# A change to a kernel

A Trainium2 kernel in raw Bass. Each change is traced through the code before it is run; then its result is given, and at the end why.

## The inputs

From the reference program:

~~~python
kernel_name = 'mk_decoder_postln_d1_seqx_r8_7a4528'
~~~

The reference program's inputs, by name, type and shape:

~~~text
x: float32 [4, 256, 512]
ctx_4096: float32 [4, 1601, 512]
L0_attn_wq: float32 [512, 6144]
L0_attn_wkv: float32 [512, 8256]
L0_attn_wo: float32 [4096, 512]
L0_xattn_Wq: float32 [512, 512]
L0_xattn_bq: float32 [512]
L0_xattn_Wk: float32 [512, 512]
L0_xattn_bk: float32 [512]
L0_ffn_w_gate: float32 [256, 512]
L0_ffn_s_wgate: float32 [256]
L0_ffn_w_up: float32 [256, 512]
L0_ffn_s_wup: float32 [256]
L0_ffn_w_down: float32 [512, 256]
L0_ffn_s_wdown: float32 [512]
L0_ffn_inv_gate: float32 [512]
L0_ffn_inv_up: float32 [512]
L0_ffn_inv_inter: float32 [256]
~~~

## The kernel

This version passes the check below. Parts that the changes do not touch are left out, as marked.

~~~python
from contextlib import ExitStack
import concourse.bass as bass
from concourse import mybir
ALU = mybir.AluOpType
ACT = mybir.ActivationFunctionType
F32 = mybir.dt.float32
F32R = mybir.dt.float32r
BF16 = mybir.dt.bfloat16
I32 = mybir.dt.int32
AX_X = mybir.AxisListType.X
P = 128
B, S, D = 4, 256, 512
# ... lines 13 to 27 left out
FNT = 13
# ... lines 29 to 58 left out
FFN_PIECES = 6
# ... lines 60 to 74 left out
def build(nc, x_rows, x_cols, w_stream, xa_wq, xa_wk, xa_bq, xa_bk, f_cols, f_rows, ffn_w, ffn_rows, ident_in, out):
    ctx = ExitStack()
    with ctx:
# ... lines 78 to 259 left out
        def landed_count(b, k):
            slot = k % RAW
            ffn = pieces_in(FNT + FFN_PIECES, slot) - pieces_in(FNT, slot)
            if type(b) is int and b == 0 and k < FNT:
                ffn = 0
            return 16 * pieces_in(PER_B, slot) * b + 16 * ((W_PIECES + FT_PIECES) // RAW + ffn + k // RAW + 1)
# ... lines 266 to 277 left out
        def _(sp):
# ... lines 279 to 302 left out
            def context(b, last):
# ... lines 304 to 310 left out
                for k in range(FNT if last else PER_B):
# ... lines 312 to 320 left out
                    elif first and k < FNT + RAW:
                        sp.wait_ge(w_lo, N2 + FNT - FFN_PIECES + last_of(FNT + FFN_PIECES, k % RAW) - FNT + 1)
                    elif k >= RAW:
# ... lines 324 to 337 left out
        def _(pool):
# ... lines 339 to 358 left out
            def smoothed(f, t):
# ... lines 360 to 363 left out
                elif type(f) is int and f == B - 1:
                    n, _, _ = g_use(f - 1, 4)
                    pool.wait_ge(g_mm, n + 1)
                elif type(f) is int and f == 0:
# ... lines 368 to 392 left out
        def _(act):
# ... lines 394 to 459 left out
                        first_columns(range(*early[s]), 0 if s < 12 else 12)
            with act.Fori(0, NG - 1) as g:
                group(g, False)
            group(NG - 1, True)
            def fetch(b, ks):
                for k in ks:
                    if k < FNT:
                        act.wait_ge(b_mm, B_USES * b + (2 * (k // DC) + 2))
                    elif k >= 16:
                        act.wait_ge(pv_x, PV_GROUPS * b + NT * (f_piece(k) // 4 + 1))
                    else:
                        act.wait_ge(b_mm, B_USES * b + 2 * FTC)
                    high2(f_dst(k), k % RAW, landed_count(b, k))
            def ffn_weights(a, z):
                for i in range(a, z):
                    slot = (FNT + i) % RAW
                    high2(ffn_dst(i), slot, 16 * ((W_PIECES + FT_PIECES) // RAW + (FNT + i) // RAW + 1))
            def transposed(f, t):
                for w in range(2):
                    n, _, g = g_use(f, 3 * t + w)
                    act.wait_ge(g_mm, n + 1)
                    nc.scalar.activation(qt8[:, w, :, :].rearrange("p c t -> p (c t)"), pj[g][:, :], ACT.Identity,
                                         bias=neg_magic).then_inc(g_free[g], 1)
            def transposed_inner(f, t):
                n, _, g = g_use(f, 6 + 2 * t)
                act.wait_ge(g_mm, n + 1)
                nc.scalar.activation(qit[:, :, :].rearrange("p c t -> p (c t)"), pj[g][:, 0:2 * P],
                                     ACT.Identity, bias=neg_magic).then_inc(g_free[g], 1)
            def exp_gate(f, t):
                act.wait_ge(gate_done, NT * f + (t + 1))
                nc.scalar.activation(silu[t], gate[t], ACT.Exp, scale=-1.0).then_inc(e_done, 1)
            def x1_high(b):
                for t in range(NT):
                    act.wait_ge(xq_mm, 4 * b + (t + 1))
                    nc.scalar.copy(x1t[:, 0, :, t * P:(t + 1) * P],
                                   ob[t][:, :].rearrange("p (c t) -> p c t", c=DC)).then_inc(x1t_hi, 1)
            def query_high(b, j):
                act.wait_ge(xq_mm, 4 * b + (3 + j))
                for o in range(2):
                    c = 2 * j + o
                    ins = nc.scalar.activation(qpt[:, 0, c, :], ob[j][:, o * S:(o + 1) * S], ACT.Identity,
                                               bias=qbias[:, c:c + 1])
                ins.then_inc(qp_hi, 1)
            def score_out(b, c, t):
                u = 2 * c + t
                w = min(FTW, CTX - c * FTW)
                if c == 0:
                    act.wait_ge(c_done, NT * b + (t + 1))
                act.wait_ge(b_mm, B_USES * b + (u + 1))
                nc.scalar.activation(xs[:, t, c * FTW:c * FTW + w], bx[u % 4][:, 0:w], ACT.Identity,
                                     bias=cb[:, t:t + 1]).then_inc(s_out, 1)
            def exp_scores(b, t):
                act.wait_ge(xb_done, NT * b + (t + 1))
                nc.scalar.activation(xs[:, t, 0:CTX], xs[:, t, 0:CTX], ACT.Exp, bias=xbias[:, t:t + 1],
                                     scale=XSCALE, accum_out=xsum[:, t:t + 1]).then_inc(x_exp, 1)
            def probs_high(b, k, tail):
                u = 2 * FTC + k
                w = P * (4 if tile_group(k, tail)[0] < PVG - 1 else 1)
                act.wait_ge(b_mm, B_USES * b + (u + 1))
                if not (type(b) is int and b == 0 and k < 2):
                    act.wait_ge(pv_x, PV_GROUPS * b + (k - 1))
                nc.scalar.copy(ptx[:, k % 2, 0, 0:w], bx[u % 4][:, 0:w]).then_inc(ptx_hi, 1)
            def x2_norm(b, t, tail=False):
                act.wait_ge(n_done, b + 1 + (t if tail else 0))
                nc.scalar.activation(x_bf[t], x2[:, t, :], ACT.Identity, bias=shift2[:, t:t + 1],
                                     scale=nt[:, B, 4, t:t + 1]).then_inc(xb_read, 1)
                act.wait_ge(xb_read, NT * b + (t + 1))
                nc.scalar.activation(x2[:, t, :], x2[:, t, :], ACT.Identity, bias=shift2[:, t:t + 1],
                                     scale=nt[:, B, 4, t:t + 1]).then_inc(x2_done, 1)
            def store(f):
                act.wait_ge(y_done, NT * f + NT)
                act.dma_start(out[f], acc[:, :, :].rearrange("p (b t) d -> p b t d", b=B)[:, f])\
                   .then_inc(out_done, 16)
            def round_(b, attend, ahead, ffn):
                f = b - 1
                start = type(b) is int and b == 0
                if ahead:
                    x1_high(b + 1)
                if attend:
                    score_out(b, 1, 0)
# ... lines 540 to 555 stand in the diff
                    score_out(b, 3, 1)
                if ahead:
# ... lines 558 to 577 stand in the diff
                if ffn:
                    transposed_inner(f, 0)
                if attend:
                    if start:
                        ffn_weights(2, 4)
                    elif ahead:
                        fetch(b, range(13, 15))
                    probs_high(b, 3, not ahead)
                    if start:
                        ffn_weights(4, 6)
                    elif ahead:
                        fetch(b, range(15, 17))
                    probs_high(b, 4, not ahead)
                    if start:
                        fetch(b, range(13, 16))
                    elif ahead:
                        fetch(b, range(17, 19))
                    probs_high(b, 5, not ahead)
                if ffn:
                    transposed_inner(f, 1)
                if attend:
                    if start:
                        fetch(b, range(16, 19))
                    if ahead:
                        fetch(b, range(19, 21))
                    probs_high(b, 6, not ahead)
                    if ahead:
                        fetch(b, range(21, 23))
                    probs_high(b, 7, not ahead)
                    if ahead:
                        fetch(b, range(23, 29))
                        for t in range(NT):
                            score_out(b + 1, 0, t)
                        for t in range(NT):
# ... lines 612 to 618 stand in the diff
            first_columns(range(14, 16), 20)
            query_high(0, 0)
            query_high(0, 1)
            act.wait_ge(set_up, 2)
            for t in range(NT):
                score_out(0, 0, t)
            round_(0, True, True, False)
            with act.Fori(1, B - 1) as b:
                round_(b, True, True, True)
            round_(B - 1, True, False, True)
            round_(B, False, False, True)
        @block.vector
        def _(dve):
            dve.wait_ge(c_in, 16 * 3)
            for w, bias in enumerate((bkc, bqc)):
                for c in range(DC):
                    nc.vector.tensor_copy(bkb[:, w, c, :], bias[:, c:c + 1].to_broadcast([P, P])).then_inc(b_rep, 1)
            dve.wait_ge(mask_set, 2)
            for c in range(DC):
                dve.wait_ge(x_hi, c + 1)
                nc.vector.tensor_tensor(xt(1)[:, c, :], qkt[:, c // 2, c % 2, :], xt(0)[:, c, :].bitcast(F32),
                                        ALU.subtract).then_inc(x_lo, 1)
            for c in range(DC):
                dve.wait_ge(a_hi, c + 1)
                nc.vector.tensor_tensor(amat[:, 1, c, :], bank[2 + c][:, :], amat[:, 0, c, :].bitcast(F32),
                                        ALU.subtract).then_inc(a_out, 1)
            dve.wait_ge(a_mm, DC + 1)
            nc.vector.tensor_copy(u_row[:, :], bank[6][:, :]).then_inc(a_out, 1)
            dve.wait_ge(a_mm, DC + 2)
            nc.vector.tensor_copy(small[:, 40:45], bank[7][:, 0:DC + 1]).then_inc(a_out, 1)
            def group(g, last):
                plan = numbered(last)
                for s in range(SLOTS + 1):
                    if s > 0:
                        for k, e in plan[s - 1]:
                            if e[0] == "o":
                                dve.wait_ge(proj, IT_BLOCKS * g + (PRE_BLOCKS + k + 1))
                                if s == 25:
                                    dve.wait_ge(acc_in, 16)
                                nc.vector.tensor_tensor(acc[:, e[1], :], acc[:, e[1], :], pj[k % 2][:, :],
                                                        ALU.add).then_inc(acc_out, 1)
                    i = s - 3
                    if 0 <= i < UNITS:
                        h, b = i // B, i % B
                        dst = at[:, :, h, b * S:(b + 1) * S]
                        dve.wait_ge(at_hi, UNITS * g + (i + 1))
                        nc.vector.tensor_tensor(dst[:, 1, :], ob[i % 2][:, 0:S], dst[:, 0, :].bitcast(F32),
                                                ALU.subtract).then_inc(at_lo, 1)
                    i = s
                    if i < UNITS:
                        n = UNITS * g + (i + 1)
                        sck = sc[i % 2][:, 0:4 * P].rearrange("p (j k) -> p j k", k=2 * P)
                        dve.wait_ge(s_mm, n)
                        for a in (0, 2 * P):
                            ins = nc.vector.tensor_tensor(sc[i % 2][:, a:a + P], sc[i % 2][:, a:a + P], mask[:, :],
                                                          ALU.add)
                        ins.then_inc(masked, 1)
                        dve.wait_ge(masked, n)
                        nc.vector.reduce_max(nmax[:, i % 4, 0:1], sc[i % 2][:, 0:P], AX_X)
                        nc.vector.reduce_max(nmax[:, i % 4, 1:2], sc[i % 2][:, P:3 * P], AX_X).then_inc(maxed, 1)
                        dve.wait_ge(maxed, n)
                        nc.vector.tensor_scalar(nbias[:, i % 4, :], nmax[:, i % 4, :], -SCALE, None,
                                                ALU.mult).then_inc(biased, 1)
                        dve.wait_ge(exped, n)
                        nc.vector.reciprocal(rinv[:, i % 4, :], rsum[:, i % 4, :]).then_inc(inverted, 1)
                        dve.wait_ge(inverted, n)
                        for q in range(NT):
                            a, z = (0, P) if q == 0 else (P, 3 * P)
                            ins = nc.vector.tensor_scalar(prob[:, i % 4, a:z], prob[:, i % 4, a:z],
                                                          rinv[:, i % 4, q:q + 1], None, ALU.mult)
                        ins.then_inc(normed, 1)
                    if last and s == 18:
                        dve.wait_ge(acc_out, TT * (NG - 1) + 6)
                        first_norm(0)
                    if last and s == 19:
                        nc.vector.memset(neg_magic, -MAGIC).then_inc(set_up, 1)
                        nc.vector.memset(xs[:, :, CTX:SW], 0.0).then_inc(set_up, 1)
                        dve.wait_ge(acc_out, TT * NG)
            att, ffn_ = Chain(dve, a_step), Chain(dve, f_step)
            def measure(ch, place, t, src):
# ... lines 699 to 745 left out
            def quant_tile(f, t):
                for w in range(2):
                    dve.wait_ge(smooth, 2 * NT * f + (2 * t + w + 1))
                    q = quantise(ffn_, xq[:, w, :], col[:, 50:51], qsc[:, t, w, 0:1], qsc[:, t, w, 1:2])
                    if w == 0:
                        ffn_.step(q)
                q.then_inc(q_done, 1)
            def gate_up(f, t):
                n, _, g = g_use(f, 2 + 3 * t)
                dve.wait_ge(g_mm, n + 1)
                nc.vector.scalar_tensor_tensor(gate[t], pj[g][:, 0:FI], qsc[:, t, 0, 0:1], s_gu[:, 0, :], ALU.mult,
                                               ALU.mult).then_inc(gate_done, 1)
                nc.vector.scalar_tensor_tensor(up[t], pj[g][:, FI:2 * FI], qsc[:, t, 1, 0:1], s_gu[:, 1, :], ALU.mult,
                                               ALU.mult).then_inc(g_free[g], 1)
            def sigmoid(f, t):
                dve.wait_ge(e_done, NT * f + (t + 1))
                y = silu[t]
                ffn_.step(nc.vector.tensor_scalar(y, y, 1.0, None, ALU.add))
                ffn_.settle()
                ffn_.step(nc.vector.reciprocal(y, y))
# ... lines 766 to 797 left out
                spread(att, b, slice(0, NT))
                if b == 0:
                    for t, row in enumerate(rows):
                        att.step(norm(x1[:, t, :], row, b, t))
                for t, row in enumerate(rows):
                    norm(row, row, b, t).then_inc(x1_done, 1)
            def constants(b):
                if type(b) is int and b == 0:
                    att.settle()
                else:
                    dve.wait_ge(x1_rows, 16 * b)
                for t in range(NT):
                    att.step(nc.vector.scalar_tensor_tensor(junk[:, :], x1[:, t, :], 1.0, u_row[:, :], ALU.mult,
                                                            ALU.mult, accum_out=cb[:, t:t + 1]))
                    att.settle()
                for t in range(NT):
                    nc.vector.tensor_scalar(cb[:, t:t + 1], cb[:, t:t + 1], bqbk, None, ALU.add).then_inc(c_done, 1)
            def x1_low(b):
                for t in range(NT):
                    dve.wait_ge(x1t_hi, NT * b + (t + 1))
                    dst = x1t[:, :, :, t * P:(t + 1) * P]
                    nc.vector.tensor_tensor(dst[:, 1, :, :], ob[t][:, :].rearrange("p (c t) -> p c t", c=DC),
                                            dst[:, 0, :, :].bitcast(F32), ALU.subtract).then_inc(o_free[t], 1)
            def query_low(b, j):
                dve.wait_ge(qp_hi, 2 * b + (j + 1))
                for o in range(2):
                    c = 2 * j + o
                    ins = nc.vector.scalar_tensor_tensor(qpt[:, 1, c, :], ob[j][:, o * S:(o + 1) * S],
                                                         qbias[:, c:c + 1], qpt[:, 0, c, :].bitcast(F32),
                                                         ALU.add, ALU.subtract)
                    if o == 0:
                        att.step(ins)
                ins.then_inc(o_free[j], 1)
            def chunk_max(b, c, t):
                w = min(FTW, CTX - c * FTW)
                dve.wait_ge(s_out, 2 * FTC * b + (2 * c + t + 1))
                att.step(nc.vector.reduce_max(mx[:, t, c:c + 1], xs[:, t, c * FTW:c * FTW + w], AX_X))
            def row_max(t):
                att.settle()
                att.step(nc.vector.reduce_max(mxa[:, t:t + 1], mx[:, t, :], AX_X))
                att.settle()
                nc.vector.tensor_scalar(xbias[:, t:t + 1], mxa[:, t:t + 1], -XSCALE, None,
                                        ALU.mult).then_inc(xb_done, 1)
            def probs_low(b, k, tail):
                u = 2 * FTC + k
                w = P * (4 if tile_group(k, tail)[0] < PVG - 1 else 1)
                dve.wait_ge(ptx_hi, PV_GROUPS * b + (k + 1))
                nc.vector.tensor_tensor(ptx[:, k % 2, 1, 0:w], bx[u % 4][:, 0:w],
                                        ptx[:, k % 2, 0, 0:w].bitcast(F32), ALU.subtract).then_inc(ptx_lo, 1)
            def attended(b, t, tail):
                dve.wait_ge(x_exp, NT * b + (t + 1))
                att.step(nc.vector.reciprocal(xinv[:, t:t + 1], xsum[:, t:t + 1]))
                att.settle()
                ffn_.settle()
                dve.wait_ge(pv_x, PV_GROUPS * b + (PVG * (t + 1) if tail else PV_GROUPS - NT + t + 1))
                nc.vector.scalar_tensor_tensor(x2[:, t, :], ob[t][:, :], xinv[:, t:t + 1], acc[:, NT * b + t, :],
                                               ALU.mult, ALU.add).then_inc(o_free[t], 1)
                dve.wait_ge(o_free[t], o_count(b, 1 if tail else 3))
                measure(ffn_, B, t, x2[:, t, :])
            def x2_shift(a, z):
                nc.vector.scalar_tensor_tensor(shift2[:, a:z], mv[:, B, a:z, 0], -1.0, nt[:, B, 4, a:z],
                                               ALU.mult, ALU.mult).then_inc(n_done, 1)
            def y_norm(f, tail):
                for t in range(NT):
                    norm(acc[:, NT * f + t, :], y_rows(tail)[:, t, :], B, NT + t).then_inc(y_done, 1)
            A_PER, F_PER = 16, 63
            def round_(b, attend, ahead, ffn, a_base, f_base):
                f = b - 1
                att.start(a_base)
                ffn_.start(f_base)
                if type(b) is int and b == 0:
                    first_norm(2)
                if ffn and attend:
                    quant_tile(f, 0)
                if ahead:
                    x1_low(b + 1)
                if attend:
                    chunk_max(b, 0, 0)
                    chunk_max(b, 0, 1)
                    chunk_max(b, 1, 0)
# ... lines 878 to 890 stand in the diff
                        row_max(t)
# ... lines 892 to 898 stand in the diff
                if ffn:
                    quant_inner(f, 0)
                    gate_up(f, 1)
                if attend:
                    probs_low(b, 1, not ahead)
                if ahead:
                    query_low(b + 1, 1)
                if ffn:
                    sigmoid(f, 1)
                    inner_tile(f, 1)
                if attend:
                    probs_low(b, 2, not ahead)
                if attend:
                    probs_low(b, 3, not ahead)
                if ffn:
                    quant_inner(f, 1)
                if attend:
                    probs_low(b, 4, not ahead)
                if ffn:
                    residual_tile(f, 0, ahead)
                if ahead:
                    constants(b + 1)
                if attend:
                    probs_low(b, 5, not ahead)
                if ffn:
                    measure_y(f, 0, ahead)
                if attend and not ahead:
                    attended(b, 0, True)
                    spread(ffn_, B, slice(0, 1))
                    x2_shift(0, 1)
                if attend:
# ... lines 930 to 938 stand in the diff
                        spread(ffn_, B, slice(1, 2 * NT))
                        x2_shift(1, NT)
                    else:
                        attended(b, 0, False)
                        attended(b, 1, False)
                        spread(ffn_, B, slice(0, 2 * NT if ffn else NT))
# ... lines 945 to 951 stand in the diff
            att.start(0)
            group(NG - 1, True)
            x1_low(0)
            constants(0)
            query_low(0, 0)
            query_low(0, 1)
            first_norm(1)
            start = att.n
            round_(0, True, True, False, start, 0)
            a0, f0 = start + att.n, ffn_.n
            with dve.Fori(1, B - 1) as b:
                round_(b, True, True, True, A_PER * b + (a0 - A_PER), F_PER * b + (f0 - F_PER))
            assert (att.n, ffn_.n) == (A_PER, F_PER), (att.n, ffn_.n)
            round_(B - 1, True, False, True, a0 + 2 * A_PER, f0 + 2 * F_PER)
            f3 = f0 + 2 * F_PER + ffn_.n
            round_(B, False, False, True, 0, f3)
        @block.tensor
        def _(pe):
            def three(out_, lhs, rhs, steps, start=True, stop=True):
                n = len(steps) * 3
                k = 0
                for st in steps:
                    for a, b in ((0, 0), (0, 1), (1, 0)):
                        ins = nc.tensor.matmul(out_, lhs(a, st), rhs(b, st), start=start and k == 0,
                                               stop=stop and k == n - 1)
                        k += 1
                return ins
            wqn, wkn = v[:, 0:4, :], v[:, 4:8, :]
            for k in range(DC):
                pe.wait_ge(ab_in[k], 32)
                for c in range(DC):
                    ins = nc.tensor.matmul(bank[2 + c][:, :], wqn[:, k, c * P:(c + 1) * P], wkn[:, k, :],
                                           start=k == 0, stop=k == DC - 1)
                    if k == DC - 1:
                        ins.then_inc(a_mm, 1)
            pe.wait_ge(b_rep, 2 * DC)
            for k in range(DC):
                ins = nc.tensor.matmul(bank[6][:, :], bkb[:, 0, k, :], wqn[:, k, :], start=k == 0, stop=k == DC - 1)
            ins.then_inc(a_mm, 1)
            for c in range(DC):
                for k in range(DC):
                    nc.tensor.matmul(bank[7][:, c:c + 1], wkn[:, k, c * P:(c + 1) * P], bqc[:, k:k + 1],
                                     start=k == 0, stop=k == DC - 1)
            for k in range(DC):
                ins = nc.tensor.matmul(bank[7][:, DC:DC + 1], bkb[:, 1, k, :], bkc[:, k:k + 1],
                                       start=k == 0, stop=k == DC - 1)
            ins.then_inc(a_mm, 1)
            def project(e, out_):
                if e[0] == "qk":
                    h, j = e[1], e[2]
                    a = (j // 2) * HALF
                    return three(out_, lambda p_, c: qkw[:, p_, h % 2, j % 2, c * P:(c + 1) * P],
                                 lambda p_, c: xt(p_)[:, c, a:a + HALF], range(DC))
                if e[0] == "v":
                    return three(out_, lambda p_, c: xt(p_)[:, c, e[1] * P:(e[1] + 1) * P],
                                 lambda p_, c: wv(p_)[:, c, :], range(DC))
                return three(out_, lambda p_, h: at[:, p_, h, e[1] * P:(e[1] + 1) * P],
                             lambda p_, h: wo(p_)[:, h, :], range(HG))
            def free_count(n):
                return n
            pe.wait_ge(x_lo, DC)
            for k in range(PRE_BLOCKS):
                if k >= 2:
                    pe.wait_ge(qkv_out, k - 1)
                if k == 0:
                    pe.wait_ge(w_lo, 1)
                if k == 1:
                    pe.wait_ge(w_lo, 2)
                if k == 4:
                    pe.wait_ge(w_lo, 6)
                project(("qk", 0, k) if k < 4 else ("v", k - 4), pj[k % 2][:, :]).then_inc(proj, 1)
            pe.wait_ge(a_out, DC + 2)
            def group(g, last, first):
                plan = numbered(last)
                for s in range(SLOTS):
                    i = s - 2
                    if 0 <= i < UNITS:
                        n = UNITS * g
                        pe.wait_ge(normed, n + (i + 1))
                        if i >= 2 or not first:
# ... lines 1032 to 1047 left out
                    for k, e in plan[s]:
# ... lines 1049 to 1063 left out
                        elif e[0] == "v":
# ... lines 1065 to 1115 left out
            def scores(b, c, t):
# ... lines 1117 to 1123 left out
                elif not first:
# ... lines 1125 to 1179 left out
            def attend_rows(b, k, ahead):
# ... lines 1181 to 1187 left out
                elif t == 0:
# ... lines 1189 to 1194 left out
            def round_(b, attend, ahead, ffn):
                f = b - 1
                if attend:
# ... lines 1198 to 1203 left out
                if attend:
                    scores(b, 2, 0)
                    scores(b, 2, 1)
                if ffn:
# ... lines 1208 to 1210 left out
                if attend and not ahead:
                    scores(b, 3, 0)
                if ffn:
# ... lines 1214 to 1216 left out
                if attend:
                    scores(b, 3, 1)
                if ffn:
# ... lines 1220 to 1222 left out
                if attend:
                    transpose_p(b, 0, not ahead)
                if ffn:
                    products(f, 1)
                if attend:
# ... lines 1228 to 1230 left out
                for k in range(PV_GROUPS):
                    if ffn and k in rest:
                        rest[k]()
                    if attend:
# ... lines 1235 to 1302 left out
~~~

## The check

Each version is built for the chip and then run in the instruction-level simulator with its race detector on. The run must end, and the outputs must be finite and agree with the reference within bounds. A version can fail by a data race, a semaphore race, a deadlock, NaN or inf, wrong values, a read of memory that it has not written, or a refusal by the build. The simulator fills memory that was never written with NaN and refuses most reads of bytes that still belong to an earlier tile.

## Change 1, to the kernel above

~~~diff
--- before.py
+++ after.py
@@ -540,16 +540,16 @@
                     fetch(b, range(0, 2))
                     score_out(b, 1, 1)
                     score_out(b, 2, 0)
-                    fetch(b, range(2, 4))
+                    fetch(b, range(2, 5 if start else 4))
                     score_out(b, 2, 1)
                 if ffn:
                     transposed(f, 0)
                 if not attend:
                     x2_norm(f, 1, True)
                 if attend:
-                    fetch(b, range(4, 6))
+                    fetch(b, range(5, 8) if start else range(4, 6))
                     score_out(b, 3, 0)
-                    fetch(b, range(6, 7))
+                    fetch(b, range(8, 9) if start else range(6, 7))
                 if ffn:
                     exp_gate(f, 0)
                 if attend:
@@ -558,20 +558,23 @@
                     query_high(b + 1, 0)
                 if ffn:
                     transposed(f, 1)
+                if not attend:
+                    store(f - 1)
                 if attend:
                     exp_scores(b, 0)
-                    fetch(b, range(7, 8))
+                    fetch(b, range(9, 11) if start else range(7, 8))
                     exp_scores(b, 1)
-                    fetch(b, range(8, 9))
+                    if not start:
+                        fetch(b, range(8, 9))
                     probs_high(b, 0, not ahead)
-                    fetch(b, range(9, 10))
+                    fetch(b, range(11, 12) if start else range(9, 10))
                     probs_high(b, 1, not ahead)
                 if ahead:
                     query_high(b + 1, 1)
                 if ffn:
                     exp_gate(f, 1)
                 if attend:
-                    fetch(b, range(10, 13))
+                    fetch(b, range(12, 13) if start else range(10, 13))
                     if start:
                         ffn_weights(0, 2)
                     probs_high(b, 2, not ahead)
@@ -612,7 +615,7 @@
                             x2_norm(b, t)
                     else:
                         x2_norm(b, 0, True)
-                if ffn:
+                if ffn and (ahead or not attend):
                     store(f)
             first_columns(range(12, 14), 20)
             x1_high(0)
@@ -878,13 +881,18 @@
                     chunk_max(b, 1, 1)
                 if type(b) is int and b == 0:
                     first_norm(3)
-                if ffn:
+                if ffn and not attend:
+                    gate_up(f, 0)
+                    sigmoid(f, 0)
+                    quant_tile(f, 1)
+                    y_norm(f - 1, True)
+                elif ffn:
                     quant_tile(f, 1)
                 if attend:
                     chunk_max(b, 2, 0)
                     chunk_max(b, 2, 1)
-                if ffn:
-                    gate_up(f, 0)
+                    if ffn:
+                        gate_up(f, 0)
                 if attend:
                     for t in range(NT):
                         chunk_max(b, 3, t)
@@ -892,7 +900,8 @@
                 if ahead:
                     query_low(b + 1, 0)
                 if ffn:
-                    sigmoid(f, 0)
+                    if attend:
+                        sigmoid(f, 0)
                     inner_tile(f, 0)
                 if attend:
                     probs_low(b, 0, not ahead)
@@ -930,9 +939,11 @@
                     probs_low(b, 6, not ahead)
                 if ffn:
                     residual_tile(f, 1, ahead)
+                if attend:
+                    probs_low(b, 7, not ahead)
+                if ffn:
                     measure_y(f, 1, ahead)
                 if attend:
-                    probs_low(b, 7, not ahead)
                     if not ahead:
                         quant_tile(b, 0)
                         attended(b, 1, True)
@@ -945,7 +956,7 @@
                         x2_shift(0, NT)
                 else:
                     spread(ffn_, B, slice(NT, 2 * NT))
-                if ffn:
+                if ffn and (ahead or not attend):
                     y_norm(f, not ahead)
             with dve.Fori(0, NG - 1) as g:
                 group(g, False)
~~~

### Trace

1. Hunks in order.
 - ACT `round_`, start only: `fetch` ranges become 0-2, 2-5, 5-8, 8-9. Touches `f_dst(k)`, raw slots `k % RAW`, and waits on `b_mm` and the landed counts.
 - ACT: `store(f - 1)` is added after `transposed(f, 1)` when `not attend`. The start fetches become 9-11, 11-12, 12-13, and `fetch(b, range(8, 9))` stays only for non-start rounds.
 - ACT end of round: `store(f)` only if `ahead or not attend`.
 - DVE: in the final round `gate_up(f, 0)`, `sigmoid(f, 0)`, `quant_tile(f, 1)`, `y_norm(f - 1, True)` run early. Other rounds keep their order.
 - DVE: `sigmoid(f, 0)` at its old place only if `attend`.
 - DVE: `probs_low(b, 7)` moves ahead of `measure_y(f, 1)`.
 - DVE end: `y_norm(f, ...)` only if `ahead or not attend`.

2. Is every piece still fetched once, in order, in round 0? The new start list is 0,1 | 2,3,4 | 5,6,7 | 8 | 9,10 | 11 | 12, and the unchanged lines continue with 13-15, 16-18, then 19-20, 21-22, 23-28. Nothing is doubled or missing. For a loop round: 0-1, 2-3, 4-5, 6, 7, 8, 9, 10-12, then 13-28, as before. Slot numbers and `landed_count(0, k)` depend on k alone, so the sequence of waits on landed counts is the old one.

3. Do the early fetches overwrite columns that PE still reads? The gate is `act.wait_ge(b_mm, B_USES * b + (2 * (k // DC) + 2))`, with DC = 4 (D/P).
 - k=4..7 needs `b_mm` 4, k=8..11 needs 6, k=12 needs 8.
 - Each wait travels with its fetch, so the overwrite stays gated wherever the call sits.

4. Can ACT block itself? A `b_mm` wait must not need a `score_out` that ACT issues later.
 - k=4 now stands before `score_out(0, 2, 1)`. `score_out(0, 1, 1)` already waited for `b_mm` 4 and `score_out(0, 2, 0)` for 5. It passes without stalling.
 - k=5..7 stand after `score_out(0, 2, 1)`, which waited for 6. k=8 needs 6, also met.
 - k=9..11 follow `score_out(0, 3, 1)`, which waited for 8. k=12 needs 8, met.
 No PE progress is newly demanded.

5. Can a landed wait block? SP reuses a slot on `sp.wait_ge(w_lo, ...)`, a count of consumed low halves. The low halves follow ACT's high halves in the same order k. Piece 4 waits for an earlier occupant of its slot, whose high half ACT issued before. The printed lines show no SP wait on `s_out` or `x_exp` for these pieces. SP lines 304-320 and most of the Pool body are left out, so a dependence of Pool on a later ACT step cannot be checked; none is printed.

6. `y_done` and stores with B = 4. `round_(0)` has no ffn. Rounds 1 and 2 (the loop, `ahead`) run f=0 and f=1: y_norm gives `y_done` 2, 4; stores wait for 2, 4. Round 3 (attend, not ahead) has f=2: neither y_norm nor store. Round 4 has f=3: `y_norm(2, True)` gives 6, `store(2)` waits for NT*2+NT = 6; at the end `y_norm(3, True)` gives 8 and `store(3)` waits for 8. Four stores in all, the same `out_done` total. The index and `tail` argument of the moved norm equal the old ones: it was `y_norm(f, not ahead)` with f=2, tail True.

7. Does the deferred store make a cycle in round 4? ACT order: `transposed(3,0)`, `x2_norm(3,1,True)`, `exp_gate(3,0)`, `transposed(3,1)`, `store(2)`, `exp_gate(3,1)`. DVE order: `gate_up(3,0)`, `sigmoid(3,0)`, `quant_tile(3,1)`, `y_norm(2)`.
 - `gate_up(3,0)` waits for g use 2, the product after transpose uses 0 and 1. Those need `quant_tile(3,0)`, issued in round 3, and `transposed(3,0)`, ACT's first item.
 - `exp_gate(3,0)` needs `gate_done` 7, given by `gate_up(3,0)`.
 - `sigmoid(3,0)` needs `e_done` 7, given by `exp_gate(3,0)`.
 - `quant_tile(3,1)` needs `smooth`, which rests on `x2_norm(3,1)`, earlier on ACT.
 - `transposed(3,1)` needs uses 3 and 4, which follow `quant_tile(3,1)`.
 - `store(2)` needs `y_norm(2)`, which waits for no ACT item after the store.
 Could PE transpose tile 1 before product 0? The use numbers put 2 ahead of 3 and 4, and `products(f, 1)` comes later than both; the PE lines 1208-1222 are left out. By the numbering the chain is acyclic.

8. Does x2's norm lose an order? Formerly `x2_norm(3,1,True)` came after `store(2)`, hence after `y_done` 6. Now only `n_done` b+1+t = 5 holds it. `x2_shift` has incremented once in each of rounds 0, 1, 2 and twice in round 3, so 5 is the last, `x2_shift(1, NT)`. It follows `attended(3,1,True)`, the spread over slice 1 to 2*NT, and `residual_tile(2,1)` on DVE. ACT writes `x_bf[1]` and `x2[:, 1, :]`. Is `y_rows(True)` that memory? `attended` wrote `x2[:, t, :]` before `y_norm(2)` in the passing order too, and y would have been destroyed; so `y_rows` is not x2. No conflict there.

9. Do y rows and their statistics survive until the later `y_norm(2)`? It reads `nt[:, B, ..., NT + t]`, written by `spread(ffn_, B, slice(1, 2 * NT))` in round 3. The next spread over NT..2*NT is at the end of round 4. `residual_tile(3, ...)`, the next writer of y, follows on DVE. Newly in between are writes of `gate[0]`, `up[0]`, `silu[0]`, `xq`, `qsc` and ACT's `qt8`. The definition of `y_rows` is left out, so overlap with those cannot be tested; names and printed uses show none.
 The acc rows 4 and 5 (NT*2+t) are read only by `store(2)`, which waits for `y_done`. `attended(3, ...)` reads rows 6 and 7. `store(3)` reads f=3 rows only.

10. Same-engine visibility on DVE. The Trainium skill's VectorE page warns that a read right after a write on that engine can be stale without a semaphore. `y_norm(2)` reads statistics from round 3; `x2_shift(1, NT)`, `gate_up` and the semaphore-held `sigmoid` stand between, and `sigmoid` calls `ffn_.settle()` after its first step, covering all earlier ffn_ steps. That is at least as strong as before. `sigmoid`'s last result is read by `inner_tile`; quant_tile and y_norm now sit between, which only lengthens the gap, and any settle in `inner_tile` counts the running n.

11. Chain counts. `y_norm` increments `y_done`, not `f_step`, so omitting it in round 3 leaves `ffn_.n` unchanged. The loop body holds the same steps (only `probs_low(b, 7)`, which increments `ptx_lo`, swaps with `measure_y`), so the assert on `(A_PER, F_PER)` holds, and `f3` matches.

12. `probs_low(b, 7)` earlier: it waits for `ptx_hi` 8*b+8 from `probs_high(b, 7)`. ACT reaches that without `measure_y(f, 1)`: its nearby waits are `b_mm`, `pv_x` and landed counts. `residual_tile(f, 1)` still precedes it, as before. PE receives `ptx_lo` sooner, and `measure_y` still reads y after residual.

13. Weighing. The riskiest new access is `y_norm(2, True)` reading y rows in round 4 beside early ACT work; `n_done` 5 and DVE order close what is visible, and `act.wait_ge(y_done, NT * f + NT)` guards the store. Unseen are `y_rows`, the Pool waits and the PE order. No printed line shows a fault, so the forecast is that the outputs agree and the run ends.

Verdict before the run: it passes the check (chance of passing: 82 in 100).

### Result

The version passed the check.

## Why change 1 passed

A near version deadlocked:

~~~text
DeadlockException: Deadlock detected!
simulate(): machine quiescent with 25 timeline(s) still parked — deadlock:
  core 0 I-2270: parked on SemWait { wait: SyncWait { sync_type: semaphore, id: 171, ant_name: Some("y_done"), wait_mode: sem_ge_imm, wait_value: Some(6), wait_reg: None }, receive_overhead_ns: 4 }
  core 0 I-3879: parked on SemWait { wait: SyncWait { sync_type: semaphore, id: 169, ant_name: Some("e_done"), wait_mode: sem_ge_imm, wait_value: Some(7), wait_reg: None }, receive_overhead_ns: 7 }
[cut]
~~~

From that version to this one:

~~~diff
--- before.py
+++ after.py
@@ -547,5 +547,4 @@
                 if not attend:
                     x2_norm(f, 1, True)
-                    store(f - 1)
                 if attend:
                     fetch(b, range(5, 8) if start else range(4, 6))
@@ -560,4 +559,6 @@
                 if ffn:
                     transposed(f, 1)
+                if not attend:
+                    store(f - 1)
                 if attend:
                     exp_scores(b, 0)
~~~

In the last call, `round_(B, False, False, True)`, f is 3. ACT runs `exp_gate(f, 0)` and `transposed(f, 1)` before `store(f - 1)`. DVE runs `gate_up(f, 0)`, `sigmoid(f, 0)`, `quant_tile(f, 1)`, then `y_norm(f - 1, True)`. The place most easily broken is the store's position.

`store(2)` waits for `y_done` NT * 2 + NT = 6, and only the deferred `y_norm(2, True)` raises the count from 4 to 6. That norm stands behind `dve.wait_ge(e_done, NT * f + (t + 1))`, which is 7, raised by `exp_gate(3, 0)`.

In the near version `store(f - 1)` stood straight after `x2_norm(f, 1, True)`, before `exp_gate(f, 0)`. ACT waited for `y_done` 6 and DVE for `e_done` 7: exactly the two waits printed, I-2270 and I-3879. Neither could move; the other parked timelines are cut from the message.

With the store after `transposed(f, 1)`, the exponential is issued first and the cycle is gone. `transposed(3, 1)` ahead of the store is safe too: it needs `quant_tile(3, 1)`, which DVE issues before the norm.

The deciding rule comes from the code and the message: an in-order queue must not hold a wait ahead of the instruction that the other queue needs in order to satisfy it. On a chip this is not run.

The trace in hindsight. The forecast was right. Step 7 decided it: it set both queue orders side by side and followed `y_done` and `e_done`, the waits of the near deadlock.

Step 9 is false in "The acc rows 4 and 5 (NT*2+t) are read only by `store(2)`": `attended(2, t, False)` reads `acc[:, NT * b + t, :]`, also rows 4 and 5, and `group` reads acc rows while accumulating. Those reads come earlier on DVE, and DVE waits for them to complete before `y_norm(2)` (on `o_free[t]` in `attended`, on `acc_out` in `group`), so the conclusion stands.

Step 8 closes the x2 overlap but never tests `x_bf[1]` against `y_rows`.

Steps 5, 7, 8, 9, 10 and 12 rest partly on left-out SP, Pool, PE, `y_rows` and chain lines. The pass settles, for the simulator only, the doubts over Pool waits, PE order and overlap with the y rows.

To carry over. When a store and the norm that feeds it are both deferred into a later round, write the two engines' queues side by side and check that every wait ahead of the norm is satisfied by an instruction issued before the store's wait.
